# A change to a kernel

A Trainium2 kernel in raw Bass. Each change is traced through the code before it is run; then its result is given, and at the end why.

## The inputs

From the reference program:

~~~python
kernel_name = 'mk_gps_d1_gnn_r8_8fad8c'
~~~

The reference program's inputs, by name, type and shape:

~~~text
x: float32 [6250, 256]
src: int32 [200000]
dst: int32 [200000]
L0_gnn_W0: float32 [256, 256]
L0_gnn_att_src0: float32 [4, 64]
L0_gnn_att_dst0: float32 [4, 64]
L0_gnn_bias0: float32 [256]
L0_gnn_ln_g0: float32 [256]
L0_gnn_ln_b0: float32 [256]
L0_gnn_W1: float32 [256, 256]
L0_gnn_att_src1: float32 [4, 64]
L0_gnn_att_dst1: float32 [4, 64]
L0_gnn_bias1: float32 [256]
L0_gnn_ln_g1: float32 [256]
L0_gnn_ln_b1: float32 [256]
L0_gnn_W2: float32 [256, 256]
L0_gnn_att_src2: float32 [1, 256]
L0_gnn_att_dst2: float32 [1, 256]
L0_gnn_bias2: float32 [256]
L0_gnn_ln_g2: float32 [256]
L0_gnn_ln_b2: float32 [256]
L0_mix_Wqkv: float32 [768, 256]
L0_mix_ln1_g: float32 [256]
L0_mix_ln1_b: float32 [256]
L0_mix_W1: float32 [256, 256]
L0_mix_b1: float32 [256]
L0_mix_W2: float32 [256, 256]
L0_mix_b2: float32 [256]
L0_mix_ln2_g: float32 [256]
L0_mix_ln2_b: float32 [256]
L0_ffn_gamma: float32 [256]
L0_ffn_beta: float32 [256]
L0_ffn_Wr: float32 [256, 8]
L0_ffn_br: float32 [8]
L0_ffn_W1: float32 [8, 256, 512]
L0_ffn_b1: float32 [8, 512]
L0_ffn_W2: float32 [8, 512, 256]
L0_ffn_b2: float32 [8, 256]
~~~

## The kernel

This version passes the check below. Parts that the changes do not touch are left out, as marked.

~~~python
from contextlib import ExitStack
import concourse.bass as bass
from concourse import mybir
F32 = mybir.dt.float32
BF16 = mybir.dt.bfloat16
I32 = mybir.dt.int32
ALU = mybir.AluOpType
ACT = mybir.ActivationFunctionType
AX = mybir.AxisListType
P = 128
N = 6250
C = 256
# ... lines 13 to 16 left out
H = 4
D = C // H
RW = C + H
GE = 2 * P
TG = -(-E // GE)
WG = 8
WS = 2 * WG
NW = 4 * (-(-(TG + NB - 1) // (4 * WG)))
# ... lines 25 to 27 left out
BIG = float(2.0 ** 120)
SLOPE = 0.2
LN_EPS = 1e-5
RING = 4
ROWS_SEEN = "a node block is at most NB - 1, as the walk clamps it"
class Chain:
    def __init__(self, eng, sem, base=0):
        self.eng, self.sem, self.base, self.n = eng, sem, base, 0
    def add(self, ins):
        ins.then_inc(self.sem, 1)
        self.n += 1
    def wait(self):
        self.eng.wait_ge(self.sem, self.base + self.n)
    def link(self, ins):
        self.add(ins)
        self.wait()
def wait_apart(eng, sem, value, passed):
    eng.wait_ge(sem, value)
    eng.sem_inc(passed, 1)
class Phase:
# ... lines 48 to 57 left out
    def sb(self, name, shape, dt=F32):
        return self.ctx.enter_context(self.nc.sbuf_tensor(f"{self.name}_{name}", shape, dt))
    def ps(self, name, shape, dt=F32):
        return self.ctx.enter_context(self.nc.psum_tensor(f"{self.name}_{name}", shape, dt))
    def sem(self, name):
        self.sems.append(self.nc.alloc_semaphore(f"{self.name}_{name}"))
        return self.sems[-1]
    def block(self):
        return self.ctx.enter_context(self.nc.Block())
def prepare_walk(nc, src, dst, st, dr):
    pad_rows = TG + 1
    with Phase(nc, "walk") as ph:
# ... lines 70 to 79 left out
        grp = ph.sb("grp", [P, GC])
        grpI = ph.sb("grpI", [P, GC], I32)
        blk = ph.sb("blk", [P, GC])
        row_blk = ph.sb("row_blk", [P, GC * P])
# ... lines 84 to 89 stand in the diff
        Sf = ph.sb("Sf", [P, GC, 2, P])
        rel = ph.sb("rel", [P, GC, 2, P])
        last = ph.sb("last", [P, GC, 2, P])
        rst = ph.sb("rst", [P, GC, 2, P], BF16)
        ps_row = ph.ps("ps_row", [P, 2, 512])
        ps_col = ph.ps("ps_col", [P, 512])
        ps_tr = ph.ps("ps_tr", [P, 4, 512])
# ... lines 97 to 116 left out
        flat = dr["dst_pad"].rearrange("t e -> (t e)")
        flat_s = dr["src_pad"].rearrange("t e -> (t e)")
        @block.sync
        def _(sp):
# ... lines 121 to 124 left out
            for n, to in enumerate((flat, flat_s)):
                sp.dma_start(to[E:pad_rows * GE].rearrange("(a b) -> a b", a=1), pad[:, n, :]).then_inc(pads_in, 16)
# ... lines 127 to 139 left out
        def _(g):
# ... lines 141 to 149 left out
            g.memset(st["ident"][:, :], 0.0).then_inc(pool, 1)
# ... lines 151 to 159 left out
            for c in range(GC):
                g.indirect_dma_start(Dg[:, c, :, :].rearrange("p a b -> p (a b)"), None, dr["dst_pad"],
                                     bass.IndirectOffsetOnAxis(grpI[:, c:c + 1], 0)).then_inc(dst_rows, 16)
                g.indirect_dma_start(Sg[:, c, :, :].rearrange("p a b -> p (a b)"), None, dr["src_pad"],
                                     bass.IndirectOffsetOnAxis(grpI[:, c:c + 1], 0)).then_inc(src_rows, 16)
        @block.vector
        def _(v):
# ... lines 167 to 184 left out
            ch.link(v.tensor_tensor(blk[:, :], iota_gp[:, :], grp[:, :], ALU.subtract))
            ch.link(v.tensor_scalar(blk[:, :], blk[:, :], float(NB - 1), float(P), ALU.min, ALU.mult))
            for c in range(2):
                ch.add(v.tensor_tensor(row_blk[:, c * rowT:(c + 1) * rowT], iota_g[:, c * rowT:(c + 1) * rowT],
                                       ps_row[:, c, 0:rowT], ALU.subtract))
            ch.wait()
            ch.link(v.tensor_scalar(row_blk[:, 0:NG], row_blk[:, 0:NG], float(NB - 1), None, ALU.min))
# ... lines 192 to 197 stand in the diff
            ch.link(v.tensor_copy(st["words"][:, :], wordS[:, :]))
            v.wait_ge(dst_rows, 16 * GC)
            v.wait_ge(src_rows, 16 * GC)
            ch.add(v.tensor_copy(Df[:, :, :, :], Dg[:, :, :, :]))
# ... lines 202 to 204 left out
            ch.wait()
            for c in range(GC):
                v.tensor_scalar(rel[:, c, :, :], Df[:, c, :, :], blk[:, c:c + 1], None, ALU.subtract).then_inc(rows_ready, 1)
            v.tensor_tensor(last[:, :, :, 0:P - 1], Df[:, :, :, 0:P - 1], Df[:, :, :, 1:P], ALU.not_equal).then_inc(rows_ready, 1)
            v.wait_ge(rows_ready, 2 + GC)
            v.tensor_scalar(rst[:, :, :, 1:P], last[:, :, :, 0:P - 1], -BIG, None, ALU.mult).then_inc(reset_ready, 1)
            for c in range(GC):
                n = min(P, NG - c * P)
                v.wait_ge(turned, c + 1)
                for m, t in enumerate(("srcT", "relT", "lastT")):
# ... lines 215 to 259 left out
def node_phase(nc, layer, st, io, dr):
    first, final = layer == 0, layer == 3
    acc, ADM, own = st["acc"], st["ADM"], st["own"]
    with Phase(nc, f"node{layer}") as ph:
# ... lines 264 to 281 left out
        tu = ph.sb("tu", [P, 2, NB * H])
        lr = ph.sb("lr", [P, 2, NB * H])
# ... lines 284 to 289 left out
        consts = ph.sem("consts")
# ... lines 291 to 320 left out
        def by_head(ap):
            return ap.rearrange("p (h f) -> p h f", h=H)
# ... lines 323 to 361 left out
        def _(g):
            g.memset(att[:, :, :], 0.0).then_inc(att_clear, 1)
            g.memset(eps[:, :], LN_EPS).then_inc(consts, 1)
            if first:
                g.memset(acc[:, :, :], 0.0).then_inc(consts, 1)
            def step(i, half, last):
                b = 2 * i + half
                g.wait_ge(h_ready, b + 2)
                to = "x2" if final else "h"
                g.dma_start(padded_rows(dr[to], i, half), Hn[:, half, :]).then_inc(h_out[half], 16)
# ... lines 372 to 375 left out
            if not first and not final:
                g.memset(acc[:, :, :], 0.0).then_inc(consts, 1)
# ... lines 378 to 383 left out
        def _(v):
            v.sem_inc(h_ready, 1)
            c0 = Chain(v, pre)
            if not final:
# ... lines 388 to 390 left out
                for k in range(2):
                    for n in range(2):
                        sc = psS[:, k * 2 * H + n * H:k * 2 * H + (n + 1) * H]
                        if n:
                            v.tensor_copy(Wx[:, k, RW:RW + H], sc).then_inc(wx_ready, 1)
                        else:
                            v.tensor_copy(by_head(Wx[:, k, 0:RW])[:, :, D], sc).then_inc(wx_ready, 1)
                    v.tensor_copy(head_view(Wx[:, k, 0:RW]), by_head(W[:, k, :])).then_inc(wx_ready, 1)
            if not first:
# ... lines 400 to 407 left out
                sums = acc[:, :, :].rearrange("p b (h f) -> p b h f", h=H)[:, :, :, D]
# ... lines 409 to 434 left out
            def finish(i, half, last):
# ... lines 436 to 445 left out
                if first:
                    v.tensor_scalar(hn, o, mv[:, half, 0:1], rstd[:, half, :], ALU.subtract, ALU.mult).then_inc(h_ready, 1)
# ... lines 448 to 469 left out
        def _(a):
            a.wait_ge(consts, 1 + first)
            if not final:
                for s in (hT_ready, ext_ready):
                    a.sem_inc(s, 2)
            if not first:
                a.wait_ge(pre, 4)
                a.activation(es[:, :, :], tu[:, 0, :].rearrange("p (b h) -> p b h", h=H), ACT.Exp).then_inc(es_ready, 1)
# ... lines 478 to 481 left out
            def step(i, half, last):
# ... lines 483 to 489 left out
                a.activation(hT[:, half, :, :].rearrange("p a b -> p (a b)"), psA[half][:, 0:C], ACT.Copy).then_inc(hT_ready, 1)
# ... lines 491 to 497 left out
                a.activation(ext[:, half, :], psB[half][:, 0:RW], ACT.Copy).then_inc(ext_ready, 1)
            over_tiles(a, step)
        @block.tensor
        def _(pe):
            if final:
                return
            pe.sem_inc(turned, 2)
            pe.sem_inc(projected, 2)
# ... lines 506 to 517 left out
            def step(i, half, last):
# ... lines 519 to 521 left out
                for k in range(2):
                    mm = pe.transpose(psA[half][:, k * P:(k + 1) * P], Hn[:, half, k * P:(k + 1) * P], st["ident"][:, :])
                mm.then_inc(turned, 1)
                pe.wait_ge(hT_ready, b + 3)
                pe.wait_ge(ext_ready, b + 1)
                for k in range(2):
                    mm = pe.matmul(psB[half][:, 0:RW + H], hT[:, half, k, :], Wx[:, k, :], start=(k == 0), stop=(k == 1))
                mm.then_inc(projected, 1)
# ... lines 530 to 562 stand in the diff
        score_ready = ph.sem("score_ready")
        score_turned = ph.sem("score_turned")
        ran = ph.sem("ran")
        run_turned = ph.sem("run_turned")
        lastv_ready = ph.sem("lastv_ready")
# ... lines 568 to 575 stand in the diff
        fd_ready = ph.sem("fd_ready")
        fade_ready = ph.sem("fade_ready")
# ... lines 578 to 590 stand in the diff
        def ghj(ap):
# ... lines 592 to 603 stand in the diff
            for g in range(WG):
                b = nc.s_assert_within(b, 0, NB - 1, skip_runtime_bounds_check_because=ROWS_SEEN)
                yield b
                if g < WG - 1:
                    b = eng.snap(b + ((word >> (6 + g)) & 1))
        @block.sync
        def _(sp):
            def step(i, r, last):
                w = 4 * i + r
                sp.wait_ge(ran, w + 1)
                sp.dma_start(reset[:, r, :], dr["reset"].rearrange("g h j e -> (g h j) e")[bass.ds(w * S3, S3), :]
# ... lines 615 to 617 left out
        def _(g):
            def step(i, r, last):
                w = 4 * i + r
                g.wait_ge(index_ready, w + 1)
                wait_apart(g, summed, WG * (w + 1), passed_pool)
                for s in range(WS):
                    g.indirect_dma_start(G[r][:, s, :], None, dr["rows"],
                                         bass.IndirectOffsetOnAxis(index[r][:, s:s + 1], 0)).then_inc(gathered[r], 16)
            over_windows(g, step)
# ... lines 627 to 651 stand in the diff
                a.wait_ge(faded, w)
# ... lines 653 to 682 stand in the diff
                pe.wait_ge(ran, w + 1 + RING)
                wait_apart(pe, lastv_ready, w, passed)
                pe.transpose(ps_s[:, 256:256 + S3], run[:, :], ident[0:S3, 0:S3]).then_inc(run_turned, 1)
# ... lines 686 to 804 stand in the diff
                v.tensor_tensor(g4[:, :, 0:D], g4[:, :, 0:D], g4[:, :, D:D + 1].broadcast_to([P, 4 * H, D]), ALU.mult
# ... lines 806 to 880 stand in the diff
        mv = ph.sb("mv", [P, NB, 2])
        sd = ph.sb("sd", [P, NB])
        rstd = ph.sb("rstd", [P, NB])
        eps = ph.sb("eps", [P, 1])
# ... lines 885 to 894 left out
        def tile(t, b):
            return t[:, bass.ds(b, 1), :].rearrange("p a c -> p (a c)")
        @block.sync
        def _(sp):
            if gain is not None:
                for n, vec in enumerate((gain, offset)):
# ... lines 901 to 910 left out
        def _(v):
# ... lines 912 to 919 left out
            if gain is None:
                with v.Fori(0, NB) as b:
                    v.tensor_scalar(tile(buf, b), tile(buf, b), tile(mv, b)[:, 0:1], rstd[:, bass.ds(b, 1)],
                                    ALU.subtract, ALU.mult).then_inc(scaled, 1)
            else:
                v.wait_ge(vecs_in, 32)
                with v.Fori(0, NB) as b:
                    v.scalar_tensor_tensor(out=tile(buf, b), in0=tile(buf, b), scalar=tile(mv, b)[:, 0:1],
                                           in1=vecs[:, 0, :], op0=ALU.subtract, op1=ALU.mult).then_inc(centred, 1)
                v.wait_ge(centred, NB)
                with v.Fori(0, NB) as b:
                    v.scalar_tensor_tensor(out=tile(buf, b), in0=tile(buf, b), scalar=rstd[:, bass.ds(b, 1)],
                                           in1=vecs[:, 1, :], op0=ALU.mult, op1=ALU.add).then_inc(scaled, 1)
            v.wait_ge(scaled, NB)
def move_tiles(nc, name, to, of):
    with Phase(nc, name) as ph:
# ... lines 936 to 941 left out
        def _(v):
            if len(of.shape) == 2 and of.shape[0] == N:
                v.memset(to[:, NB - 1, :], 0.0).then_inc(cleared, 1)
        @block.sync
        def _(sp):
            if len(of.shape) == 2 and of.shape[0] == N:
                full = (NB - 1) * P
                sp.dma_start(to[:, 0:NB - 1, :], of[0:full, :].rearrange("(b p) c -> p b c", p=P)).then_inc(moved, 16)
                sp.wait_ge(cleared, 1)
                sp.dma_start(to[0:TAIL, NB - 1, :], of[full:N, :]).then_inc(moved, 16)
                sp.wait_ge(moved, 32)
            else:
                sp.dma_start(rows(to, 0, NB), rows(of, 0, NB)).then_inc(moved, 16)
# ... lines 955 to 957 left out
GH = P // M_D
def turn_weights(nc, name, w_dram, out, ident):
    rows = w_dram.shape[0]
    with Phase(nc, name) as ph:
        w = ph.sb("w", [P, rows // P, C])
        ps = [ph.ps(f"ps{k}", [P, 512]) for k in range(2)]
# ... lines 964 to 996 left out
        mm = pe.transpose(ps[:, k * P:(k + 1) * P], stage[:, half, k * P:(k + 1) * P], ident[:, :])
    return mm
def mix_keys(nc, st, XN, WT, KV):
    ident = st["ident"]
    VW = P + 2
    with Phase(nc, "keys") as ph:
# ... lines 1003 to 1030 left out
        def _(pe):
            for s in (turned, kv_ready, outer):
                pe.sem_inc(s, 2)
            pe.wait_ge(ones_set, 1)
            def keys_values(b, half):
                pe.wait_ge(staged, b + 1)
                pe.wait_ge(xT_ready, b + 1)
                turn_tile(pe, stage, half, psA[half], ident).then_inc(turned, 1)
# ... lines 1039 to 1065 left out
        def _(a):
            a.sem_inc(xT_ready, 2)
            a.sem_inc(v_ready, 2)
            a.wait_ge(ones_set, 1)
            def step(i, half, last):
# ... lines 1071 to 1073 left out
                a.activation(xs[:, half, :], psA[half][:, 0:C], ACT.Copy).then_inc(xT_ready, 1)
# ... lines 1075 to 1104 left out
def mix_queries(nc, st, XN, WT, KV):
    ident = st["ident"]
    with Phase(nc, "queries") as ph:
# ... lines 1108 to 1125 left out
        chain = ph.sem("chain")
# ... lines 1127 to 1174 left out
        def _(v):
# ... lines 1176 to 1185 left out
            def result(b, half):
# ... lines 1187 to 1193 left out
                for g in range(2):
                    ins = v.tensor_tensor(t[:, half, g * P:(g + 1) * P].rearrange("p (h m) -> p h m", h=GH),
# ... lines 1196 to 1210 left out
def mix_mlp(nc, st, io, XN, W1T, W2T):
    ident = st["ident"]
    with Phase(nc, "mlp") as ph:
# ... lines 1214 to 1230 left out
        added = ph.sem("added")
# ... lines 1232 to 1241 left out
        def _(pe):
            for s in (turned, hidden, y_ready):
                pe.sem_inc(s, 2)
            def up(b, half):
# ... lines 1246 to 1255 left out
            def down(b, half):
# ... lines 1257 to 1270 left out
        def _(a):
# ... lines 1272 to 1279 left out
            def step(i, half, last):
# ... lines 1281 to 1285 left out
                for g in range(2):
                    ins = a.activation(hs[:, half, g * P:(g + 1) * P], psH[half][:, g * P:(g + 1) * P], ACT.Gelu,
# ... lines 1288 to 1309 left out
def route(nc, st, io, XN, xT, wts):
    ident, iota = st["ident"], st["iota"]
    with Phase(nc, "route") as ph:
# ... lines 1313 to 1317 left out
        top = ph.sb("top", [P, NB, 8])
# ... lines 1319 to 1335 left out
        chain = ph.sem("chain")
# ... lines 1337 to 1378 left out
        def _(v):
            v.sem_inc(biased, 2)
# ... lines 1381 to 1387 left out
            for b in range(NB):
                v.max(top[:, b, :], lg[:, b, :]).then_inc(topped, 1)
            v.wait_ge(topped, NB)
            for b in range(NB):
                v.max_index(topi[:, b, :], top[:, b, :], lg[:, b, :]).then_inc(found, 1)
            v.tensor_tensor(gap[:, :], top[:, :, 1], top[:, :, 0], ALU.subtract).then_inc(gap_ready, 1)
# ... lines 1394 to 1404 left out
            ch.wait()
            for k in range(2):
                ch.add(v.tensor_tensor(pick[:, k, :, :], pick[:, k, :, :], w[:, :, k:k + 1].broadcast_to([P, NB, EX]), ALU.mult))
            ch.wait()
            ch.link(v.tensor_tensor(wts[:, :, :], pick[:, 0, :, :], pick[:, 1, :, :], ALU.add))
def experts(nc, st, io, xT, wts, dr, out):
    ident = st["ident"]
    with Phase(nc, "experts") as ph:
# ... lines 1413 to 1438 left out
        R = EX + 1
# ... lines 1440 to 1460 left out
        def _(g):
            g.sem_inc(stored, 2)
            def step(i, half, nt):
                q = 2 * i + half
                g.wait_ge(w_turned, q + 1)
                g.tensor_copy(wst[:, 0:nt, :], wts[:, bass.ds(q * GT, nt), :]).then_inc(staged, 1)
# ... lines 1467 to 1473 left out
                g.sem_inc(stored, 1)
            over_groups(g, step)
        @block.tensor
        def _(pe):
            pe.sem_inc(w_turned, 1)
            pe.sem_inc(y_ready, 1)
            pe.wait_ge(w1_in, 16 * (EX + 1))
            pe.wait_ge(w2_in, 16 * (EX + 1))
            def step(i, half, nt):
# ... lines 1483 to 1485 left out
                def up(e):
# ... lines 1487 to 1494 left out
                def down(e):
# ... lines 1496 to 1518 left out
        def _(a):
            a.sem_inc(gelu_ready, HC)
            a.wait_ge(w1_in, 16 * (EX + 1))
            def step(i, half, nt):
# ... lines 1523 to 1527 left out
                a.activation(wT[:, 0:nt * P], psH[0][0:EX, 0:nt * P], ACT.Copy).then_inc(wT_ready, 1)
# ... lines 1529 to 1537 left out
        def _(v):
            v.sem_inc(y_read, 1)
            def step(i, half, nt):
# ... lines 1541 to 1544 left out
                for e in range(-1, EX):
                    for t in range(nt):
                        v.wait_ge(y_ready, y0 + (e + 1) * nt + t + 1)
                        y = Y[:, half, t, :]
                        if e < 0:
                            ins = v.tensor_tensor(y, psY[t][:, 0:C], X2[:, half, t, :], ALU.add)
                        else:
                            v.wait_ge(y_read, y0 + e * nt + t + 1)
                            ins = v.scalar_tensor_tensor(out=y, in0=psY[t][:, 0:C],
                                                         scalar=wts[:, bass.ds(q * GT + t, 1), e:e + 1].rearrange("p a b -> p (a b)"),
                                                         in1=y, op0=ALU.mult, op1=ALU.add)
                        ins.then_inc(y_read, 1)
            over_groups(v, step)
def build(nc, io, out):
    def dram(name, shape, dt=F32):
        return nc.dram_tensor(name, shape, dt, kind="Internal").ap()
    dr = {"src_pad": dram("src_pad", (TG + 1, GE), I32), "dst_pad": dram("dst_pad", (TG + 1, GE), I32),
          "reset": dram("reset", (NG, H, 2, P), BF16), "rows": dram("rows", (NPAD, RW)),
          "h": dram("h", (NPAD, C)), "mix": dram("mix", (NPAD, C)), "x2": dram("x2", (NPAD, C))}
    with ExitStack() as ctx:
        def sb(name, shape, dt=F32):
            return ctx.enter_context(nc.sbuf_tensor(name, shape, dt))
        st = {"ident": sb("ident", [P, P]), "iota": sb("iota", [P, P])}
        with ExitStack() as inner:
            def sbi(name, shape, dt=F32):
                return inner.enter_context(nc.sbuf_tensor(name, shape, dt))
# ... lines 1571 to 1576 stand in the diff
                WT = mx.enter_context(nc.sbuf_tensor("WT", [P, 2, 3 * C], F32))
                W1T = mx.enter_context(nc.sbuf_tensor("W1T", [P, 2, C], F32))
                W2T = mx.enter_context(nc.sbuf_tensor("W2T", [P, 2, C], F32))
                KV = mx.enter_context(nc.sbuf_tensor("KV", [P, 2, P + GH], F32))
                turn_weights(nc, "turn_qkv", io["mix_Wqkv"], WT, st["ident"])
                turn_weights(nc, "turn_w1", io["mix_W1"], W1T, st["ident"])
                turn_weights(nc, "turn_w2", io["mix_W2"], W2T, st["ident"])
# ... lines 1584 to 1591 left out
            st["acc"] = sbi("acc", [P, NB, RW])
            st["ADM"] = sbi("ADM", [P, NB, 2 * H])
            st["own"] = sbi("own", [P, NB, H])
# ... lines 1595 to 1625 left out
~~~

## The check

Each version is built for the chip and then run in the instruction-level simulator with its race detector on. The run must end, and the outputs must be finite and agree with the reference within bounds. A version can fail by a data race, a semaphore race, a deadlock, NaN or inf, wrong values, a read of memory that it has not written, or a refusal by the build. The simulator fills memory that was never written with NaN and refuses most reads of bytes that still belong to an earlier tile.

## Change 1, to the kernel above

~~~diff
--- before.py
+++ after.py
@@ -84,6 +84,7 @@
         wordF = ph.sb("wordF", [P, NW, WG])
         wordS = ph.sb("wordS", [P, NW])
         pow2 = ph.sb("pow2", [P, WG])
+        rise = ph.sb("rise", [P, NW, WG])
         Dg = ph.sb("Dg", [P, GC, 2, P], I32)
         Sg = ph.sb("Sg", [P, GC, 2, P], I32)
         Df = ph.sb("Df", [P, GC, 2, P])
@@ -192,6 +193,15 @@
             rb = row_blk[:, 0:NG].rearrange("p (w g) -> p w g", g=WG)
             ch.add(v.tensor_copy(wordF[:, :, 0:1], rb[:, :, 0:1]))
             ch.link(v.tensor_tensor(wordF[:, :, 1:WG], rb[:, :, 1:WG], rb[:, :, 0:WG - 1], ALU.subtract))
+            ch.link(v.tensor_scalar(rise[:, :, 1:WG], wordF[:, :, 1:WG], -BIG, None, ALU.mult))
+            for h in range(H):
+                up = st["rises"][:, :, 0, h * WG:(h + 1) * WG]
+                down = st["rises"][:, :, 1, h * WG:(h + 1) * WG]
+                ch.add(v.tensor_copy(up[:, :, 1:WG], rise[:, :, 1:WG]))
+                for n in range(1, WG):
+                    ch.add(v.tensor_copy(down[:, :, n:n + 1], rise[:, :, WG - n:WG - n + 1]))
+                for to in (up, down):
+                    ch.add(v.memset(to[:, :, 0:1], -BIG))
             ch.link(v.tensor_tensor(wordF[:, :, 1:WG], wordF[:, :, 1:WG],
                                     pow2[:, 1:WG].unsqueeze(1).broadcast_to([P, NW, WG - 1]), ALU.mult))
             ch.link(v.tensor_reduce(wordS[:, :], wordF[:, :, :], AX.X, ALU.add))
@@ -530,33 +540,45 @@
             over_tiles(pe, step)
 def edge_phase(nc, layer, st, dr):
     acc, ADM, ident, iota = st["acc"], st["ADM"], st["ident"], st["iota"]
-    srcT, relT, lastT, words = (st[n] for n in ("srcT", "relT", "lastT", "words"))
+    srcT, relT, lastT, words, rises = (st[n] for n in ("srcT", "relT", "lastT", "words", "rises"))
     S3 = WS * H
+    GH4 = WG * H
+    BANKS = 4
     with Phase(nc, f"edges{layer}") as ph:
         G = [ph.sb(f"G{r}", [P, WS, RW]) for r in range(RING)]
         index = [ph.sb(f"index{r}", [P, WS], I32) for r in range(RING)]
         reset = ph.sb("reset", [S3, RING, P], BF16)
+        identb = ph.sb("identb", [P, P], BF16)
+        OHb = [ph.sb(f"OHb{k}", [P, WS, P], BF16) for k in range(2)]
         OH = [ph.sb(f"OH{k}", [P, WS, P]) for k in range(2)]
-        OHT = [ph.sb(f"OHT{k}", [P, WS, P]) for k in range(2)]
+        OHT = ph.sb("OHT", [P, WS, P], BF16)
         score = [ph.sb(f"score{k}", [P, S3]) for k in range(2)]
         run = ph.sb("run", [S3, P])
-        lastv = ph.sb("lastv", [P, WS, H + 1])
+        masked = ph.sb("masked", [P, S3])
+        rest = ph.sb("rest", [P, S3])
+        lastv = ph.sb("lastv", [P, 3, WS, 8], BF16)
         absent = ph.sb("absent", [P, WS])
         seg = ph.sb("seg", [P, WS, H])
-        segm = ph.sb("segm", [P, WG, H])
-        adv = ph.sb("adv", [P, S3])
-        tu = ph.sb("tu", [P, 2, S3])
-        lr = ph.sb("lr", [P, 2, S3])
+        here = ph.sb("here", [P, H, WG])
+        before = ph.sb("before", [P, H, WG])
+        after = ph.sb("after", [P, H, WG])
+        node = [ph.sb(f"node{k}", [P, WG, 2 * H]) for k in range(2)]
+        top = ph.sb("top", [P, WG, H])
+        logit = ph.sb("logit", [P, WG + 1, H])
+        fin = ph.sb("fin", [P, WG + 1, 2 * H])
+        rest2 = ph.sb("rest2", [P, WG * 2 * H])
+        parts = ph.sb("parts", [P, 3, WG, 2 * H], BF16)
+        tu = ph.sb("tu", [P, S3])
+        lr = ph.sb("lr", [P, S3])
         diff = ph.sb("diff", [P, S3])
-        old = ph.sb("old", [P, 2, H])
-        fl = ph.sb("fl", [P, 2, H])
         fd = ph.sb("fd", [P, H])
         fade = ph.sb("fade", [P, H])
         ps_s = ph.ps("ps_s", [P, 512])
-        ps_t = [ph.ps(f"ps_t{k}", [P, 512]) for k in range(2)]
-        ps_seg = ph.ps("ps_seg", [P, WS, 8])
-        ps_ad = ph.ps("ps_ad", [P, WS, 8])
-        ps_o = [ph.ps(f"ps_o{k}", [P, 512]) for k in range(2)]
+        ps_t = [ph.ps(f"ps_t{k}", [P, 1024], BF16) for k in range(2)]
+        ps_small = ph.ps("ps_small", [P, 2, WS, 8])
+        ps_seg, ps_ad = ps_small[:, 0, :, :], ps_small[:, 1, :, :]
+        ps_o = [ph.ps(f"ps_o{k}", [P, 512]) for k in range(BANKS)]
+        consts = ph.sem("consts")
         index_ready = ph.sem("index_ready")
         gathered = [ph.sem(f"gathered{r}") for r in range(RING)]
         reset_in = [ph.sem(f"reset_in{r}") for r in range(RING)]
@@ -568,8 +590,12 @@
         oh_ready = ph.sem("oh_ready")
         oh_turned = ph.sem("oh_turned")
         oht_ready = ph.sem("oht_ready")
+        ohf_ready = ph.sem("ohf_ready")
+        node_ready = ph.sem("node_ready")
         seg_ready = ph.sem("seg_ready")
-        max_ready = ph.sem("max_ready")
+        top_ready = ph.sem("top_ready")
+        top_kept = ph.sem("top_kept")
+        parts_ready = ph.sem("parts_ready")
         ad_ready = ph.sem("ad_ready")
         diff_ready = ph.sem("diff_ready")
         weights_ready = ph.sem("weights_ready")
@@ -578,13 +604,10 @@
         weighed = ph.sem("weighed")
         summed = ph.sem("summed")
         added = ph.sem("added")
-        chain_a = ph.sem("chain_a")
-        chain_m = ph.sem("chain_m")
-        chain_f = ph.sem("chain_f")
-        chain_d = ph.sem("chain_d")
+        faded = ph.sem("faded")
+        chain = ph.sem("chain")
         passed = ph.sem("passed")
         passed_pool = ph.sem("passed_pool")
-        faded = ph.sem("faded")
         block = ph.block()
         def by_head(ap):
             return ap.rearrange("p s (h f) -> p s h f", h=H)
@@ -592,12 +615,16 @@
             return ap.rearrange("p (g j) h -> p g h j", j=2)
         def as_ghj(ap):
             return ap.rearrange("p (g h j) -> p g h j", h=H, j=2)
+        def row(ap, b):
+            return ap[:, bass.ds(b, 1), :].rearrange("p a h -> p (a h)")
         def over_windows(eng, step):
             with eng.Fori(0, NW // RING - 1) as i:
                 for r in range(RING):
                     step(i, r, False)
             for r in range(RING):
                 step(NW // RING - 1, r, r == RING - 1)
+        def exists(i, r, ahead):
+            return not isinstance(i, int) or r + ahead < RING
         def blocks_of(eng, w):
             word = eng.value_load(words[0:1, bass.ds(w, 1)], min_val=0, max_val=64 * 2 ** (WG - 1) - 1)
             b = eng.snap(word & 63)
@@ -627,25 +654,38 @@
         @block.scalar
         def _(a):
             a.sem_inc(oht_ready, 2)
-            a.sem_inc(score_ready, 2)
             def make_index(w, r, i):
                 if i is not None:
                     a.wait_ge(gathered[r], 16 * WS * i)
                 a.activation(index[r][:, :], srcT[:, bass.ds(w * WG, WG), :].rearrange("p g j -> p (g j)"), ACT.Copy
                              ).then_inc(index_ready, 1)
-            def first_stage(w, i, r):
-                k = r % 2
-                for c in range(4):
-                    a.wait_ge(oh_turned, 4 * w + c + 1)
+            def copy_onehots(w, r):
+                for c in range(2):
+                    a.wait_ge(oh_turned, 2 * w + c + 1)
                     if c == 0:
                         a.wait_ge(ad_ready, w + 1)
-                    a.activation(OHT[k][:, 4 * c:4 * c + 4, :].rearrange("p s e -> p (s e)"), ps_t[c % 2][:, :], ACT.Copy
+                    a.activation(OHT[:, 8 * c:8 * c + 8, :].rearrange("p s e -> p (s e)"), ps_t[c][:, :], ACT.Copy
                                  ).then_inc(oht_ready, 1)
+                a.wait_ge(summed, WG * w + WG * (RING - 1))
+                for c in range(2):
+                    a.activation(OH[r % 2][:, 8 * c:8 * c + 8, :], OHb[r % 2][:, 8 * c:8 * c + 8, :], ACT.Copy
+                                 ).then_inc(ohf_ready, 1)
+            def copy_scores(w, i, r):
                 a.wait_ge(gathered[r], 16 * WS * (i + 1))
                 a.wait_ge(diff_ready, w + 1)
-                a.activation(as_ghj(score[k][:, :]), ghj(by_head(G[r][:, :, :])[:, :, :, D]), ACT.Copy
+                a.activation(as_ghj(score[r % 2][:, :]), ghj(by_head(G[r][:, :, :])[:, :, :, D]), ACT.Copy
                              ).then_inc(score_ready, 1)
-            def weigh(w, r):
+            def load_node(w, r):
+                a.wait_ge(top_kept, w + 1)
+                for g, b in enumerate(blocks_of(a, w)):
+                    ins = a.activation(node[r % 2][:, g, :], row(ADM, b), ACT.Copy)
+                ins.then_inc(node_ready, 1)
+            def keep_top(w):
+                a.wait_ge(top_ready, w + 1)
+                for g, b in enumerate(blocks_of(a, w)):
+                    ins = a.activation(row(ADM[:, :, H:2 * H], b), top[:, g, :], ACT.Copy)
+                ins.then_inc(top_kept, 1)
+            def exponentials(w, r):
                 a.wait_ge(diff_ready, w + 3)
                 a.activation(ghj(by_head(G[r][:, :, :])[:, :, :, D]), as_ghj(diff[:, :]), ACT.Exp).then_inc(weights_ready, 1)
                 a.wait_ge(fd_ready, w + 1)
@@ -653,30 +693,42 @@
                 a.activation(fade[:, :], fd[:, :], ACT.Exp).then_inc(fade_ready, 1)
             for r in range(RING):
                 make_index(r, r, None)
-            first_stage(0, 0, 0)
-            weigh(0, 0)
+            a.sem_inc(top_kept, 1)
+            load_node(0, 0)
+            copy_onehots(0, 0)
+            copy_scores(0, 0, 0)
+            exponentials(0, 0)
+            copy_scores(1, 0, 1)
+            keep_top(0)
+            load_node(1, 1)
             def step(i, r, last):
                 w = 4 * i + r
                 n = (r + 1) % RING
                 if not isinstance(i, int):
                     make_index(w + RING, r, i + 1)
-                if not last:
-                    first_stage(w + 1, i + (r + 1) // RING, n)
-                    weigh(w + 1, n)
+                if last:
+                    return
+                copy_onehots(w + 1, n)
+                exponentials(w + 1, n)
+                if exists(i, r, 2):
+                    copy_scores(w + 2, i + (r + 2) // RING, (r + 2) % RING)
+                keep_top(w + 1)
+                if exists(i, r, 2):
+                    load_node(w + 2, r)
             over_windows(a, step)
         @block.tensor
         def _(pe):
             pe.sem_inc(summed, WG * RING)
-            pe.sem_inc(ad_ready, 2)
-            def turn_onehots(w, r):
-                for c in range(4):
-                    pe.wait_ge(oh_ready, 4 * w + c + 1)
-                    pe.wait_ge(oht_ready, 4 * w + c + 1)
-                    for s in range(4):
-                        mm = pe.transpose(ps_t[c % 2][:, s * P:(s + 1) * P], OH[r % 2][:, 4 * c + s, :], ident[:, :])
-                    mm.then_inc(oh_turned, 1)
+            pe.sem_inc(ad_ready, 1)
+            pe.wait_ge(consts, 3)
+            def turn_onehots(w, r, c):
+                pe.wait_ge(oh_ready, 4 * w + 2 * c + 2)
+                pe.wait_ge(oht_ready, 2 * w + c + 1)
+                for s in range(8):
+                    mm = pe.transpose(ps_t[c][:, s * P:(s + 1) * P], OHb[r % 2][:, 8 * c + s, :], identb[:, :])
+                mm.then_inc(oh_turned, 1)
             def turn_scores(w, r):
-                pe.wait_ge(score_ready, w + 3)
+                pe.wait_ge(score_ready, w + 1)
                 wait_apart(pe, ran, w + RING, passed)
                 pe.transpose(ps_s[0:S3, 0:P], score[r % 2][:, :], ident[:, :]).then_inc(score_turned, 1)
             def turn_run(w):
@@ -686,119 +738,130 @@
             def segments(w, r):
                 pe.wait_ge(lastv_ready, w + 1)
                 for s in range(WS):
-                    mm = pe.matmul(ps_seg[:, s, 0:H + 1], OH[r % 2][:, s, :], lastv[:, s, :], start=True, stop=True)
+                    for k in range(3):
+                        mm = pe.matmul(ps_seg[:, s, 0:H + 1], OHb[r % 2][:, s, :], lastv[:, k, s, 0:H + 1],
+                                       start=(k == 0), stop=(k == 2))
                 mm.then_inc(seg_ready, 1)
             def spread(w, r):
-                for g, b in enumerate(blocks_of(pe, w)):
-                    if g == 0:
-                        pe.wait_ge(oht_ready, 4 * w + 6)
-                        pe.wait_ge(max_ready, w + 1)
-                        pe.wait_ge(diff_ready, w + 2)
-                    for j in range(2):
-                        s = 2 * g + j
-                        mm = pe.matmul(ps_ad[:, s, :], OHT[r % 2][:, s, :],
-                                       ADM[:, bass.ds(b, 1), :].rearrange("p a x -> p (a x)"), start=True, stop=True)
+                pe.wait_ge(oht_ready, 2 * w + 4)
+                pe.wait_ge(parts_ready, w + 1)
+                for s in range(WS):
+                    for k in range(3):
+                        mm = pe.matmul(ps_ad[:, s, :], OHT[:, s, :], parts[:, k, s // 2, :],
+                                       start=(k == 0), stop=(k == 2))
                 mm.then_inc(ad_ready, 1)
             def sums(w, r, groups):
                 for g in groups:
+                    if g % 4 == 0:
+                        pe.wait_ge(ohf_ready, 2 * w + g // 4 + 1)
                     if g % 2 == 0:
                         pe.wait_ge(weighed, 4 * w + g // 2 + 1)
                     pe.wait_ge(added, WG * w + g + 1)
                     for j in range(2):
-                        mm = pe.matmul(ps_o[g % 2][:, 0:RW], OH[r % 2][:, 2 * g + j, :], G[r][:, 2 * g + j, :],
+                        mm = pe.matmul(ps_o[g % BANKS][:, 0:RW], OH[r % 2][:, 2 * g + j, :], G[r][:, 2 * g + j, :],
                                        start=(j == 0), stop=(j == 1))
                     mm.then_inc(summed, 1)
-            turn_onehots(0, 0)
+            turn_onehots(0, 0, 0)
+            turn_onehots(0, 0, 1)
             turn_scores(0, 0)
             turn_run(0)
             segments(0, 0)
             spread(0, 0)
+            turn_onehots(1, 1, 0)
+            turn_onehots(1, 1, 1)
+            turn_scores(1, 1)
             def step(i, r, last):
                 w = 4 * i + r
                 n = (r + 1) % RING
-                sums(w, r, range(0, 2))
-                if not last:
-                    turn_onehots(w + 1, n)
-                    turn_scores(w + 1, n)
-                sums(w, r, range(2, 5))
                 if not last:
                     turn_run(w + 1)
-                sums(w, r, range(5, 6))
+                sums(w, r, range(0, 1))
                 if not last:
                     segments(w + 1, n)
-                sums(w, r, range(6, WG))
+                sums(w, r, range(1, 3))
                 if not last:
                     spread(w + 1, n)
+                sums(w, r, range(3, 6))
+                if exists(i, r, 2):
+                    turn_onehots(w + 2, r, 0)
+                sums(w, r, range(6, WG))
+                if exists(i, r, 2):
+                    turn_onehots(w + 2, r, 1)
+                    turn_scores(w + 2, r)
             over_windows(pe, step)
         @block.vector
         def _(v):
             v.sem_inc(ran, RING)
             v.sem_inc(diff_ready, 2)
-            v.sem_inc(added, 2)
-            def onehots(w, r, c):
-                v.wait_ge(summed, WG * w + WG * (RING - 1))
+            v.sem_inc(added, BANKS)
+            v.tensor_copy(identb[:, :], ident[:, :]).then_inc(consts, 1)
+            v.memset(lastv[:, :, :, :], 0.0).then_inc(consts, 1)
+            v.memset(fin[:, :, :], 0.0).then_inc(consts, 1)
+            v.wait_ge(consts, 3)
+            def onehots(w, r, c, again=True):
+                if again and c == 0:
+                    v.wait_ge(ohf_ready, 2 * (w - 2) + 2)
                 rel = relT[:, bass.ds(w * WG + 2 * c, 2), :].rearrange("p g j -> p (g j)")
-                v.tensor_tensor(OH[r % 2][:, 4 * c:4 * c + 4, :], iota[:, :].unsqueeze(1).broadcast_to([P, 4, P]),
+                v.tensor_tensor(OHb[r % 2][:, 4 * c:4 * c + 4, :], iota[:, :].unsqueeze(1).broadcast_to([P, 4, P]),
                                 rel.unsqueeze(2).broadcast_to([P, 4, P]), ALU.is_equal).then_inc(oh_ready, 1)
+            STEPS = 21
+            def split(ch, x, to, left):
+                ch.link(v.tensor_copy(to[0], x))
+                ch.link(v.tensor_tensor(left, x, to[0], ALU.subtract))
+                ch.link(v.tensor_copy(to[1], left))
+                return v.tensor_tensor(to[2], left, to[1], ALU.subtract)
             def scan(w, i, r):
                 v.wait_ge(score_turned, w + 1)
                 v.wait_ge(reset_in[r], 16 * (i + 1))
                 v.wait_ge(run_turned, w)
                 v.tensor_tensor_scan(run[:, :], reset[:, r, :], ps_s[0:S3, 0:P], -BIG, ALU.add, ALU.max).then_inc(ran, 1)
-            def last_values(w):
+                return Chain(v, chain, STEPS * w)
+            def last_values(w, ch):
                 v.wait_ge(run_turned, w + 1)
                 v.wait_ge(seg_ready, w)
                 ls = lastT[:, bass.ds(w * WG, WG), :]
-                v.tensor_copy(lastv[:, :, H], ls.rearrange("p g j -> p (g j)")).then_inc(chain_a, 1)
-                for h in range(H):
-                    ins = v.tensor_tensor(lastv[:, :, h].rearrange("p (g j) -> p g j", j=2),
-                                          as_ghj(ps_s[:, 256:256 + S3])[:, :, h, :], ls, ALU.mult)
-                    ins.then_inc(*((lastv_ready, 1) if h == H - 1 else (chain_a, 1)))
-            def segment_max(w):
-                ch = Chain(v, chain_a, (H + 2) * w + H)
+                ch.add(v.tensor_copy(lastv[:, 0, :, H], ls.rearrange("p g j -> p (g j)")))
+                ch.link(v.tensor_tensor(as_ghj(masked[:, :]), as_ghj(ps_s[:, 256:256 + S3]),
+                                        ls.unsqueeze(2).broadcast_to([P, WG, H, 2]), ALU.mult))
+                split(ch, as_ghj(masked[:, :]), [ghj(lastv[:, k, :, 0:H]) for k in range(3)],
+                      as_ghj(rest[:, :])).then_inc(lastv_ready, 1)
+            def node_terms(w, r, ch):
+                v.wait_ge(node_ready, w + 1)
+                nd = node[r % 2]
+                ch.add(v.tensor_tensor(logit[:, WG, :], nd[:, 0, 0:H], nd[:, 0, H:2 * H], ALU.add))
+                ch.add(v.tensor_copy(fin[:, 0:WG, 0:H], nd[:, :, 0:H]))
+            def maxima(w, r, ch):
                 v.wait_ge(seg_ready, w + 1)
                 ch.link(v.tensor_scalar(absent[:, :], ps_seg[:, :, H], 1.0, BIG, ALU.subtract, ALU.mult))
                 ch.link(v.tensor_tensor(seg[:, :, :], ps_seg[:, :, 0:H], absent[:, :].unsqueeze(2).broadcast_to([P, WS, H]), ALU.add))
-                assert ch.n == 2
-            def block_row(ap, b):
-                return ap[:, bass.ds(b, 1), :].rearrange("p a h -> p (a h)")
-            def maxima_begin(w, b):
-                ch = Chain(v, chain_m, (WG + 5) * w)
-                pair = seg[:, :, :].rearrange("p (g j) h -> p g j h", j=2)
-                ch.add(v.tensor_tensor(old[:, 0, :], block_row(ADM[:, :, H:2 * H], b), block_row(ADM[:, :, 0:H], b), ALU.add))
-                ch.link(v.tensor_tensor(segm[:, :, :], pair[:, :, 0, :], pair[:, :, 1, :], ALU.max))
-                return ch
-            def maximum(g, b, ch):
-                if g > 0:
-                    ch.wait()
-                ms = block_row(ADM[:, :, H:2 * H], b)
-                ins = v.tensor_tensor(ms, ms, segm[:, g, :], ALU.max)
-                if g == WG - 1:
-                    ins.then_inc(max_ready, 1)
-                else:
-                    ch.add(ins)
-            def fading(w, b):
-                ch = Chain(v, chain_f, 2 * w)
-                v.wait_ge(max_ready, w + 1)
-                ch.link(v.tensor_tensor(old[:, 1, :], block_row(ADM[:, :, H:2 * H], b), block_row(ADM[:, :, 0:H], b), ALU.add))
-                ch.link(v.scalar_tensor_tensor(out=fl[:, :, :], in0=old[:, :, :], scalar=SLOPE, in1=old[:, :, :],
+                pair = seg[:, :, :].rearrange("p (g j) h -> p h g j", j=2)
+                ch.link(v.tensor_tensor(here[:, :, :], pair[:, :, :, 0], pair[:, :, :, 1], ALU.max))
+                ch.link(v.tensor_tensor(here[:, :, :], here[:, :, :], node[r % 2][:, :, H:2 * H].rearrange("p g h -> p h g"), ALU.max))
+                flat = [t[:, :, :].rearrange("p h g -> p (h g)") for t in (here, before, after)]
+                rise = [rises[:, bass.ds(w, 1), k, :].rearrange("p a x -> p (a x)") for k in range(2)]
+                ch.add(v.tensor_tensor_scan(flat[1], rise[0], flat[0], -BIG, ALU.add, ALU.max))
+                ch.link(v.tensor_tensor_scan(flat[2][:, ::-1], rise[1], flat[0][:, ::-1], -BIG, ALU.add, ALU.max))
+                v.wait_ge(top_kept, w + 1)
+                v.tensor_tensor(top[:, :, :].rearrange("p g h -> p h g"), before[:, :, :], after[:, :, :], ALU.max).then_inc(top_ready, 1)
+                v.wait_ge(top_ready, w + 1)
+            def greatest(w, r, ch):
+                ch.link(v.tensor_tensor(logit[:, 0:WG, :], top[:, :, :], node[r % 2][:, :, 0:H], ALU.add))
+                ch.link(v.scalar_tensor_tensor(out=fin[:, :, H:2 * H], in0=logit[:, :, :], scalar=SLOPE, in1=logit[:, :, :],
                                                op0=ALU.mult, op1=ALU.max))
+                x = fin[:, 0:WG, :]
+                split(ch, x, [parts[:, k, :, :] for k in range(3)],
+                      rest2[:, :].rearrange("p (g x) -> p g x", g=WG)).then_inc(parts_ready, 1)
                 v.wait_ge(fade_ready, w)
-                v.tensor_tensor(fd[:, :], fl[:, 0, :], fl[:, 1, :], ALU.subtract).then_inc(fd_ready, 1)
-            def spread_terms(w, r):
-                ch = Chain(v, chain_m, (WG + 5) * w + WG + 1)
-                v.wait_ge(ad_ready, w + 3)
-                ad, ms = ghj(ps_ad[:, :, 0:H]), ghj(ps_ad[:, :, H:2 * H])
-                ch.add(v.tensor_copy(as_ghj(adv[:, :]), ad))
-                ch.link(v.tensor_tensor(as_ghj(tu[:, 0, :]), as_ghj(score[r % 2][:, :]), ad, ALU.add))
-                ch.link(v.tensor_tensor(as_ghj(tu[:, 1, :]), ms, as_ghj(adv[:, :]), ALU.add))
-                ch.link(v.scalar_tensor_tensor(out=lr[:, :, :], in0=tu[:, :, :], scalar=SLOPE, in1=tu[:, :, :],
+                v.tensor_tensor(fd[:, :], fin[:, WG, H:2 * H], fin[:, 0, H:2 * H], ALU.subtract).then_inc(fd_ready, 1)
+            def spread_terms(w, r, ch):
+                v.wait_ge(ad_ready, w + 2)
+                ch.link(v.tensor_tensor(as_ghj(tu[:, :]), as_ghj(score[r % 2][:, :]), ghj(ps_ad[:, :, 0:H]), ALU.add))
+                ch.link(v.scalar_tensor_tensor(out=lr[:, :], in0=tu[:, :], scalar=SLOPE, in1=tu[:, :],
                                                op0=ALU.mult, op1=ALU.max))
-                assert ch.n == 4
                 v.wait_ge(weights_ready, w)
-                v.tensor_tensor(diff[:, :], lr[:, 0, :], lr[:, 1, :], ALU.subtract).then_inc(chain_d, 1)
-                v.wait_ge(chain_d, w + 1)
+                ch.link(v.tensor_tensor(as_ghj(diff[:, :]), as_ghj(lr[:, :]), ghj(ps_ad[:, :, H:2 * H]), ALU.subtract))
                 v.tensor_scalar(diff[:, :], diff[:, :], 0.0, None, ALU.min).then_inc(diff_ready, 1)
+                assert ch.n == STEPS, ch.n
             def weigh(w, r, c):
                 v.wait_ge(weights_ready, w + 1)
                 g4 = G[r][:, 4 * c:4 * c + 4, :].rearrange("p s (h f) -> p (s h) f", h=H)
@@ -806,75 +869,54 @@
                                 ).then_inc(weighed, 1)
             def fade_sums(w, b):
                 v.wait_ge(fade_ready, w + 1)
-                v.wait_ge(added, WG * w + 2)
-                a = block_row(acc, b).rearrange("p (h f) -> p h f", h=H)
+                v.wait_ge(added, WG * w + BANKS)
+                a = row(acc, b).rearrange("p (h f) -> p h f", h=H)
                 v.tensor_tensor(a, a, fade[:, :].unsqueeze(2).broadcast_to([P, H, D + 1]), ALU.mult).then_inc(faded, 1)
             def add(w, g, b):
                 v.wait_ge(summed, WG * w + g + 1 + WG * RING)
                 if g == 0:
                     v.wait_ge(faded, w + 1)
                 else:
-                    v.wait_ge(added, WG * w + g + 2)
-                a = block_row(acc, b)
-                v.tensor_tensor(a, a, ps_o[g % 2][:, 0:RW], ALU.add).then_inc(added, 1)
+                    v.wait_ge(added, WG * w + g + BANKS)
+                a = row(acc, b)
+                v.tensor_tensor(a, a, ps_o[g % BANKS][:, 0:RW], ALU.add).then_inc(added, 1)
             for w in range(2):
                 for c in range(4):
-                    onehots(w, w, c)
-            scan(0, 0, 0)
-            last_values(0)
-            segment_max(0)
-            for g, b in enumerate(blocks_of(v, 0)):
-                if g == 0:
-                    b0 = b
-                    ch = maxima_begin(0, b)
-                maximum(g, b, ch)
-            fading(0, b0)
-            spread_terms(0, 0)
+                    onehots(w, w, c, False)
+            ch = scan(0, 0, 0)
+            last_values(0, ch)
+            node_terms(0, 0, ch)
+            maxima(0, 0, ch)
+            greatest(0, 0, ch)
+            spread_terms(0, 0, ch)
             def step(i, r, last):
                 w = 4 * i + r
                 n = (r + 1) % RING
-                more = not (isinstance(i, int) and r >= 2)
+                if not last:
+                    ch = scan(w + 1, i + (r + 1) // RING, n)
                 weigh(w, r, 0)
+                if not last:
+                    last_values(w + 1, ch)
+                    node_terms(w + 1, n, ch)
                 weigh(w, r, 1)
+                if not last:
+                    maxima(w + 1, n, ch)
+                    greatest(w + 1, n, ch)
                 this = blocks_of(v, w)
                 b = next(this)
                 fade_sums(w, b)
                 add(w, 0, b)
+                weigh(w, r, 2)
                 add(w, 1, next(this))
-                weigh(w, r, 2)
-                add(w, 2, next(this))
+                if not last:
+                    spread_terms(w + 1, n, ch)
                 weigh(w, r, 3)
-                add(w, 3, next(this))
-                if not last:
-                    scan(w + 1, i + (r + 1) // RING, n)
-                add(w, 4, next(this))
-                if not last:
-                    last_values(w + 1)
-                add(w, 5, next(this))
-                if not last:
-                    segment_max(w + 1)
-                add(w, 6, next(this))
-                b = next(this)
-                if last:
-                    add(w, 7, b)
-                    return
-                following = blocks_of(v, w + 1)
-                b0 = next(following)
-                ch = maxima_begin(w + 1, b0)
-                maximum(0, b0, ch)
-                add(w, 7, b)
-                for g, b in enumerate(following, 1):
-                    maximum(g, b, ch)
-                fading(w + 1, b0)
-                if more:
-                    onehots(w + 2, r, 0)
-                    onehots(w + 2, r, 1)
-                spread_terms(w + 1, n)
-                if more:
-                    onehots(w + 2, r, 2)
-                    onehots(w + 2, r, 3)
+                for g in range(2, WG):
+                    add(w, g, next(this))
+                    if g < 6 and exists(i, r, 2):
+                        onehots(w + 2, r, g - 2)
             over_windows(v, step)
-            v.wait_ge(added, WG * NW + 2)
+            v.wait_ge(added, WG * NW + BANKS)
 def normalize_tiles(nc, name, buf, gain, offset):
     with Phase(nc, name) as ph:
         stats = ph.sb("stats", [P, NB, 6])
@@ -1571,6 +1613,7 @@
             for n in ("srcT", "relT", "lastT"):
                 st[n] = sbi(n, [P, NG, 2])
             st["words"] = sbi("words", [P, NW], I32)
+            st["rises"] = sbi("rises", [P, NW, 2, H * WG], BF16)
             prepare_walk(nc, io["src"], io["dst"], st, dr)
             with ExitStack() as mx:
                 XN = mx.enter_context(nc.sbuf_tensor("XN", [P, NB, C], F32))
~~~

### Trace

1. The hunks, in order.
- Walk: adds `rise` [P, NW, 8] and fills `st["rises"]` from `wordF`.
- Edge buffers: adds `OHb`, `identb`, `parts`, `node`, `top`, `fin`, `here`, `before`, `after`. `OHT` becomes one bf16 buffer and `lastv` three bf16 planes. `ps_t` becomes bf16, `ps_seg` and `ps_ad` share `ps_small`, and `ps_o` has four tiles.
- Semaphores: adds `consts`, `ohf_ready`, `node_ready`, `top_ready`, `top_kept`, `parts_ready`; four chains become `chain`.
- Helpers `row` and `exists`.
- ScalarE: `copy_onehots`, `copy_scores`, `load_node`, `keep_top`; the `score_ready` preset goes.
- TensorE: bf16 transposes, three-part matmuls, `ad_ready` preset 1, new order.
- VectorE: `split`, two scans in `maxima`, `added` preset 4, new order.
- `build`: allocates `rises`.

2. Walk. `rise` is linked before `wordF` is scaled in place. The copies write columns 1..7 and the memsets column 0, so they are disjoint. In the reversed scan, position n is group 7-n, which must reset when its block differs from group 8-n. That is `rise[WG - n]`, as written. Whether `row_blk` is equal on all partitions is decided in lines left out.

3. PSUM and operands. `ps_s` takes 1 bank, `ps_t` 2 (1024 × 2 B each), `ps_small` 1 (1 KiB), `ps_o` 4, which makes 8 of 8. The Trainium skill, "PSUM — Partial Sum Buffer", states that transposes write the input dtype, so bf16 `ps_t` is legal. Each transpose output is 128 unit-step elements at byte 256·s. Each VectorE instruction takes at most one PSUM input. On `[:, ::-1]` as a scan operand the Trainium skill does not say. The SBUF total cannot be formed without NW.

4. Does the shared bank `ps_small` collide? `spread(w)` waits `parts_ready >= w + 1`, raised after both `ps_seg` reads in `maxima(w)` were linked. `segments(w+1)` waits `lastv_ready >= w + 2`, raised after the linked `ps_ad` reads of `spread_terms(w)`. These waits also replace the removed `diff_ready` wait in `spread`. The k = 0..2 groups run one after another, so no `start=True` hits an open group.

5. `ps_s`. `turn_scores(w+2)` follows `segments(w+1)`, whose `lastv_ready` wait covers the read of columns 256 onward. Its `ran >= w + 6` is the preset 4 plus scans 0..w+1. Both readers are done.

6. One-hot counts.
- `turn_onehots(w, c)` waits `oht_ready >= 2w + c + 1`. The preset is 2, and copy (w-1, c) brings it to exactly that value.
- `spread` waits 2w + 4, which is both copies of w.
- `copy_onehots(w)` waits `ad_ready >= w + 1`: the preset for w = 0, `spread(w-1)` afterwards.
- `summed >= 8w + 24` is met by the preset 32 for w = 0 and 1. For w = 2 it is 40, the end of `sums(0)`, the last reader of `OH[0]`.
- `onehots(2)` waits `ohf_ready >= 2`, and `maxima(0)` already waited `seg_ready >= 1`.
- `sums` waits `ohf_ready` 2w + 1 for slots 0..7 and 2w + 2 for slots 8..15.

7. Sums and scores. `sums(w, g)` waits `added >= 8w + g + 1`. The add of group g-4, same bank, raises `added` to 4 + 8w + g - 3, the same value. `add` waits 8w + g + 4, the previous add. `copy_scores(2)` waits `diff_ready >= 3`, which is `spread_terms(0)`, the reader of `score[0]`. `turn_scores` waits w + 1 with no preset, which matches.

8. Chain count: `last_values` 2 + 3 = 5, `node_terms` 2, `maxima` 6, `greatest` 2 + 3 = 5, `spread_terms` 3. The sum is 21, equal to `STEPS`. Column H of `lastv` planes 1 and 2 comes from the memset, guarded by `consts >= 3` on both engines.

9. Is there a cycle? In step w, ScalarE's `exponentials(w+1)` needs `spread_terms(w+1)`, hence `spread(w+1)`, hence `greatest(w+1)`. That needs `node_ready` and `top_kept` at w + 2, both raised in ScalarE's step w-1. `turn_onehots(w+2, 0)` needs one-hots issued after adds 2 and 3, whose sums come earlier on TensorE. `turn_onehots(w+2, 1)` follows sum 7 and needs add 5. In the tail, `exists` drops w+2 for r ≥ 2 on all three engines alike. Every wait has an earlier producer.

10. Values. Three bf16 parts carry 24 mantissa bits, and the one-hots are exact. The max of `before` and `after` gives the max over all groups of one block, including the stored max from `node`. `fd` is `fin[:, WG]` minus `fin[:, 0]`, old minus new for the first block, as before. The lowest scan sum is -2^121, which is finite.

11. `node` and `top`. `load_node(w)` waits `top_kept >= w + 1`: preset 1, plus `keep_top(0..w-1)`. `load_node(w+2)` follows the wait `top_ready >= w + 2`, after the linked reads of `node` in `greatest(w)`. `top` is rewritten only after `top_kept >= w + 1`. Its eight loads write distinct `node[:, g, :]`.

12. The neighbours inside `keep_top`. The loop issues eight times `a.activation(row(ADM[:, :, H:2 * H], b), top[:, g, :], ACT.Copy)`, with no wait between them and one increment on the last. Do two of them name the same bytes? `blocks_of` advances `b` by `(word >> (6 + g)) & 1`, which is 0 or 1. With N = 6250 and P = 128 there are 49 blocks, and 8·NW ≥ TG + 48 groups. Once the groups outnumber blocks plus windows, some window holds neighbours with the same `b`. The two scans exist for this case. Then activations g and g+1 write the same 16 bytes per partition of `ADM`. The old `maximum` had `if g > 0: ch.wait()` between its updates of that row, and that wait went with the removed block. The PSUM page states that the ScalarE queue is FIFO, which is issue order. The Trainium skill, "ScalarE: Activation LUTs", states that back-to-back activations overlap. No completion order of their writes is stated. The two values are equal by step 10, so the output would not change, but no line orders the two writes.

13. Weighing. Space in PSUM, counts, cycles and values close. The reversed scan operand and the SBUF total are open build risks that the printed lines do not decide. The one unordered pair is the repeated write of an `ADM` row in `keep_top`, met on every schedule at the first window with a repeated block, probably `keep_top(0)` in the prologue. The version would pass only if same-engine writes to one address count as ordered. The forecast is a data race on `ADM`.

Verdict before the run: it fails with a data race (chance of passing: 38 in 100).

### Result

The version failed with a data race.

~~~text
RaceCondition: Single-core race (core 0)
WRITE(ADM) without proper synchronization with prior op WRITE(ADM) which is Activation instruction #710, but this WRITE is only synchronized with Activation instructions through #706.
Prior Instruction I-3135 : ACT Activation out=[dt.float32@ADM_set:R[Activation_tmp_3133][[392, 128], [1, 4]]] in=[dt.float32@edges0_top_set:[[32, 128], [1, 4]], 0, 1, 0] func=ActivationFunctionType.Copy 
Current Instruction I-3150 : ACT Activation out=[dt.float32@ADM_set:R[Activation_tmp_3148][[392, 128], [1, 4]]] in=[dt.float32@edges0_top_set+4:[[32, 128], [1, 4]], 0, 1, 0] func=ActivationFunctionType.Copy 
~~~

## Trying a fix

Step 12 found this fault. The message's two Activation writes to `ADM`, #710 (I-3135) and I-3150, read `edges0_top_set` at offsets 0 and 4, so they are groups 0 and 1 of `keep_top`. A repair must order all eight writes, whichever blocks repeat.

~~~diff
--- before.py
+++ after.py
@@ -596,4 +596,5 @@
         top_ready = ph.sem("top_ready")
         top_kept = ph.sem("top_kept")
+        row_kept = ph.sem("row_kept")
         parts_ready = ph.sem("parts_ready")
         ad_ready = ph.sem("ad_ready")
@@ -684,6 +685,8 @@
                 a.wait_ge(top_ready, w + 1)
                 for g, b in enumerate(blocks_of(a, w)):
+                    if g > 0:
+                        a.wait_ge(row_kept, (WG - 1) * w + g)
                     ins = a.activation(row(ADM[:, :, H:2 * H], b), top[:, g, :], ACT.Copy)
-                ins.then_inc(top_kept, 1)
+                    ins.then_inc(row_kept if g < WG - 1 else top_kept, 1)
             def exponentials(w, r):
                 a.wait_ge(diff_ready, w + 3)
~~~

Each window adds seven to `row_kept`, so the wait for 7w + g is met exactly by the write of group g - 1. The eighth write raises `top_kept`, whose count is unchanged, and `load_node(w+1)` waits for it before the next `keep_top`. The waits depend only on earlier ScalarE writes, so no cycle appears. One semaphore more is a small risk; a race or wrong values later in the run, hidden so far, weigh more. Chance of passing: 77 in 100.

The patched version passed the check.

The pass confirms that ordering the copies of `keep_top` removes the race, and that no other fault stops the version under this check (not run on a chip). The patch cures the fault: each copy now waits for the one before it. It also orders copies whose rows differ. Linked writes on VectorE, as in the old `maximum`, would be another place, with `STEPS` raised to match (not tried).

## Why change 1 failed

The rule comes from the message: a ScalarE write over an earlier ScalarE write needs a wait or an explicit drain between them, since issue order in the queue does not count as synchronization. It does not reach the matmuls of one accumulation group: those of `segments` write the same PSUM bytes with no wait between them, and the patched version passed with them. The register values are not printed, so an equal `b` in the two copies is inferred.

Before the change, `maximum` held these updates apart with `if g > 0: ch.wait()` on VectorE.

By the code, the greater of the two scans is the same maximum for every group of one block in the window, provided that `row_blk` is equal on all partitions, which left-out lines decide. Then either write order leaves the same bytes, and only the checker objects (not run on a chip).

The trace in hindsight. Step 12 decided it: it named the unwaited `ADM` writes and the lost `ch.wait()`, and the patched version passed with that order put back.

Step 2 left the uniformity of `row_blk` to omitted lines. Step 12 did not place the repeated block, and step 13's "probably `keep_top(0)`" was a guess.

The result settles step 13's condition for ScalarE: its writes to one address do not count as ordered by the queue alone. The build accepted the reversed scan operand and the SBUF total, and the patched version keeps both; that says nothing of the reversed scan on a chip (not run).

To carry over. When a loop writes through a register-held index that may repeat, as `b` from `blocks_of` does, check that a wait or an explicit drain before each write covers the previous write, a wait by that write's own increment or that of a later compute instruction of its engine, even on one engine, as ScalarE here, and with equal values. When such an update moves to another engine, check that its per-step wait moved with it.
